# A change to a kernel

A Trainium2 kernel in raw Bass. Each change is traced through the code before it is run; then its result is given, and at the end why.

## The inputs

From the reference program:

~~~python
kernel_name = 'mk_early_fusion_d1_tok_img1024_r4_8d2848'
~~~

The reference program's inputs, by name, type and shape:

~~~text
x: float32 [16, 3, 96, 96]
txt: float32 [16, 128, 256]
L0_tok_W: float32 [768, 256]
L0_tok_b: float32 [256]
L0_tok_cls_token: float32 [1, 1, 256]
L0_attn_W_qkv: float32 [768, 256]
L0_attn_W_o: float32 [256, 256]
L0_ffn_router_w: float32 [256, 8]
L0_ffn_w1: float32 [8, 256, 1024]
L0_ffn_b1: float32 [8, 1024]
L0_ffn_w2: float32 [8, 1024, 256]
L0_ffn_b2: float32 [8, 256]
L0_ffn_gamma: float32 [8, 256]
L0_ffn_beta: float32 [8, 256]
~~~

## The kernel

This version passes the check below. Parts that the changes do not touch are left out, as marked.

~~~python
from contextlib import ExitStack
import numpy as np
import concourse.bass as bass
from concourse import mybir
F32 = mybir.dt.float32
F16 = mybir.dt.float16
BF16 = mybir.dt.bfloat16
I32 = mybir.dt.int32
U32 = mybir.dt.uint32
ALU = mybir.AluOpType
ACT = mybir.ActivationFunctionType
AX = mybir.AxisListType
P = 128
NB, CH, IMG, PATCH = 16, 3, 96, 16
GRID = IMG // PATCH
NPATCH = GRID * GRID
KP = CH * PATCH * PATCH // P
D = 256
KD = D // P
TXT = 128
S = 1 + NPATCH + TXT
SR = S + 1
TAIL = S - P
HEAD = 1 + NPATCH
NH, DK = 16, 16
PAIRS = NH // 2
E, FF = 8, 1024
KF = FF // P
N = NB * S
# ... lines 30 to 33 left out
WSCALE = 64.0
VSCALE = 8.0
# ... lines 36 to 42 left out
def wait_apart(eng, sem, value, stood):
    if not isinstance(value, int):
        value = eng.to_reg(value)
    eng.wait_ge(stood, 1)
    eng.wait_ge(sem, value)
# ... lines 48 to 50 left out
    def __call__(self, ins, alone=False):
# ... lines 52 to 57 left out
def stage_attention(nc, a, wts):
    W1H, W1L, W2H, W2L = wts
    with ExitStack() as ctx:
        sb = lambda n, s, d: ctx.enter_context(nc.sbuf_tensor(n, s, d))
        ps = lambda n, s, d=F32: ctx.enter_context(nc.psum_tensor(n, s, d))
        sem = lambda n: ctx.enter_context(nc.semaphore(n))
        ident = sb("ident", [P, P], F32)
        ident_h = sb("ident_h", [P, P], F16)
        ident_b = sb("ident_b", [P, P], BF16)
        mask_m = sb("mask_m", [P, P], BF16)
        mask_t = sb("mask_t", [P, S], BF16)
        cosT = sb("cosT", [P, 2, DK], F32)
        sinT = sb("sinT", [P, 2, DK], F32)
# ... lines 71 to 73 left out
        wq_h = sb("wq_h", [P, KD, 3 * D], F16)
        wq_l = sb("wq_l", [P, KD, 3 * D], F16)
        wo_h = sb("wo_h", [P, KD, D], F16)
        wo_l = sb("wo_l", [P, KD, D], F16)
        rw = sb("rw", [P, KD, E], F32)
# ... lines 79 to 83 left out
        ve1 = sb("ve1", [P, 2, 1], F32)
        rs1 = sb("rs1", [P, 2, 1], F32)
        xh = sb("xh", [P, KD, 2 * P], F16)
        xl = sb("xl", [P, KD, 2 * P], F16)
        rt1 = sb("rt1", [P, 2, 2 * D], F32)
# ... lines 89 to 96 stand in the diff
        mx_t = sb("mx_t", [P, 8], F32)
        mT_m = sb("mT_m", [2 * PAIRS, P], F16)
# ... lines 99 to 115 stand in the diff
        ve2 = sb("ve2", [P, 2, 1], F32)
        rs2 = sb("rs2", [P, 2, 1], F32)
        XR = sb("XR", [P, 2, 2, XROW], F32)
        lg = sb("lg", [P, 2, E], F32)
        m8 = sb("m8", [P, 2, 8], F32)
# ... lines 121 to 135 left out
        small = PT[:, :, :, :].rearrange("p a j t -> p (a j t)")
        wq32 = small[:, 0:3 * D * KD].rearrange("p (k f) -> p k f", k=KD)
        wo32 = small[:, 3 * D * KD:4 * D * KD].rearrange("p (k f) -> p k f", k=KD)
# ... lines 139 to 146 left out
        A6 = ps("A6", [P, 512])
        A7 = ps("A7", [P, 512])
        AQ = ps("AQ", [P, 2, 512])
        AS = [ps("AS0", [P, 512]), ps("AS1", [P, 512])]
        AT = [ps("AT0", [P, 512]), ps("AT1", [P, 512])]
# ... lines 152 to 159 stand in the diff
        block = ctx.enter_context(nc.Block())
        def await_(eng, name, value):
            if isinstance(value, int) and value <= 0:
                return
            eng.wait_ge(s[name], value)
        def there(b):
            return not isinstance(b, int) or 0 <= b < NB
# ... lines 167 to 177 left out
        def _(sp):
# ... lines 179 to 185 left out
            def load_rows(dst, b, landed):
# ... lines 187 to 189 left out
                sp.dma_start(dst[0:TAIL, 1, :], txt[bass.ds(b * TXT + P - HEAD, TAIL), :]).then_inc(landed, 16)
# ... lines 191 to 196 left out
            def move_maxima(b, par):
                sp.wait_ge(s["mt_ok"], 2 * b + 2)
                rows = QA[48:113:64, par]
                sp.dma_start(rows[:, :, 0:P], mT_m[:, :]).then_inc(s["mrow"], 16)
                for c, (a0, n, gap) in zip((0, 6), TAIL_UNITS):
                    for g in range(2):
                        sp.dma_start(rows[:, a0 + g * gap:a0 + g * gap + n, P:S],
                                     mT_t[c:c + 2 * n, 64 * g:64 * g + TAIL]).then_inc(s["mrow"], 16)
            def store_h2(b):
                sp.wait_ge(s["h2_ok"], b + 1)
                sp.dma_start(a["h2_rows"][bass.ds(b * S, P), :], HR[:, 0, :]).then_inc(s["h2_out"], 16)
                sp.dma_start(a["h2_rows"][bass.ds(b * S + P, TAIL), :], HR[0:TAIL, 1, :]).then_inc(s["h2_out"], 16)
# ... lines 209 to 212 left out
            sp.wait_ge(s["cleared"], 1)
            load_rows(H, 0, s["h_in"])
            load_w1(0)
            def one(b, par):
                if there(b + 1):
                    await_(sp, "xn_ok", b + 1)
                    load_rows(H, b + 1, s["h_in"])
                if there(b) and there(b - 1):
                    await_(sp, "wlo", 2 * b)
# ... lines 222 to 224 left out
                if there(b - 2):
# ... lines 226 to 228 left out
                    await_(sp, "x2_ok", normed)
                    await_(sp, "h2_out", stored)
                    load_rows(HR, b - 2, s["hr_in"])
                if there(b):
                    await_(sp, "wlo", 2 * b + 1)
                    load_w2(b)
                if there(b - 1):
                    move_maxima(b - 1, 1 - par)
            rounds(sp, one)
            sp.wait_ge(s["h2_out"], 32 * NB)
        @block.gpsimd
# ... lines 240 to 248 stand in the diff
                nc.gpsimd.memset(consts[:, i:i + 1], v)
            nc.gpsimd.memset(blk[:, :, 0, :, 48:SLOT], 0.0)
            nc.gpsimd.memset(blk[:, :, 1, :, 48:49], MSCALE)
            nc.gpsimd.memset(blk[:, :, 1, :, 49:SLOT], 0.0).then_inc(s["cleared"], 1)
            pool.wait_ge(s["const_in"], 16 * (len(CONSTS) + 1))
            nc.gpsimd.tensor_copy(dest[:, :, :], route_c[:, 18:22].rearrange("p (a b) -> p a b", a=2)).then_inc(s["ready"], 1)
            pool.wait_ge(s["cleared"], 1)
# ... lines 256 to 258 left out
            def rope(b):
                pool.wait_ge(s["rt_ok"], 3 * b + 3)
                await_(pool, "hi_ok", 4 * b)
                nc.gpsimd.tensor_tensor(rt1[:, :, :], rt1[:, :, :], rt2[:, :, :], ALU.add).then_inc(s["rope_ok"], 1)
            def lows(b):
                pool.wait_ge(s["hi_ok"], 4 * b + 4)
                r = rt1[:, :, :].rearrange("p a (q h d) -> p a q h d", q=2, h=NH)
                for q, slot in ((0, 2), (1, 1)):
                    nc.gpsimd.tensor_tensor(blk[:, :, q, :, slot * DK:(slot + 1) * DK], r[:, :, q],
                                            blk[:, :, q, :, 0:DK], ALU.subtract).then_inc(s["lo_ok"], 1)
            def select(b, units):
                for u in units:
                    a0, n = ST_UNITS[u // 2]
                    wait_apart(pool, s["exp_ok"], 8 * b + u + 1, s["cleared"])
                    v = PT[:, u % 2, a0:a0 + n, 0:P]
                    nc.gpsimd.affine_select(out=v, in_=v, compare_op=ALU.is_ge, fill=0.0, base=0,
                                            pattern=[[0, n], [1, P]], channel_multiplier=-1).then_inc(s["sel_ok"], 1)
            def select_tail(b):
                wait_apart(pool, s["exp_ok"], 8 * b + 8, s["cleared"])
# ... lines 278 to 288 stand in the diff
                nc.gpsimd.tensor_tensor(e1[:, :, :], ed[:, :, :], consts[:, 0:1].rearrange("p (o a) -> p o a", o=1).to_broadcast([P, 2, 1]),
                                        ALU.add).then_inc(s["gate_step"], 1)
                pool.wait_ge(s["gate_step"], 4 * b + 1)
                nc.gpsimd.tensor_tensor(XR[:, :, 0, D:D + 1], e1[:, :, :],
                                        consts[:, 1:2].rearrange("p (o a) -> p o a", o=1).to_broadcast([P, 2, 1]),
                                        ALU.pow).then_inc(s["gate_step"], 1)
                pool.wait_ge(s["gate_step"], 4 * b + 2)
                nc.gpsimd.tensor_tensor(XR[:, :, 1, D:D + 1], XR[:, :, 0, D:D + 1], ed[:, :, :], ALU.mult).then_inc(s["gate_step"], 1)
                step = consts[:, 2:3].rearrange("p (o a) -> p o a", o=1).to_broadcast([P, 2, 2])
                nc.gpsimd.tensor_tensor(dest[:, :, :], dest[:, :, :], step, ALU.add).then_inc(s["gate_step"], 1)
                pool.wait_ge(s["gate_step"], 4 * b + 4)
                nc.gpsimd.tensor_tensor(XR[:, :, :, D + 1:D + 2].rearrange("p a c o -> p a (c o)"), dest[:, :, :],
                                        consts[:, 3:4].rearrange("p (o a) -> p o a", o=1).to_broadcast([P, 2, 2]), ALU.add).then_inc(s["row_ok"], 1)
            def scatter(b):
                wait_apart(pool, s["row_ok"], b + 1, s["cleared"])
                pool.wait_ge(s["x2b_ok"], b + 1)
                pool.wait_ge(s["slot_ok"], b + 1)
                for half, n in ((0, P), (1, TAIL)):
# ... lines 307 to 311 left out
            def one(b, par):
                if there(b + 1) and there(b):
                    rsqrt(ve1, rs1, "rs1_ok", "ve1_ok", b + 1)
                if there(b - 3):
                    rsqrt(ve2, rs2, "rs2_ok", "ve2_ok", b - 3)
                if there(b - 2):
                    select(b - 2, range(6))
# ... lines 319 to 326 stand in the diff
                    gates(b - 3)
                    scatter(b - 3)
            rounds(pool, one)
            pool.wait_ge(s["scattered"], 64 * NB)
        @block.scalar
        def _(act):
            act.dma_start(pw, a["tok_w"].rearrange("(k p) d -> p k d", p=P)).then_inc(s["tokw_in"], 16)
            act.dma_start(pb, a["tok_b"].rearrange("(a d) -> a d", a=1).to_broadcast([P, D])).then_inc(s["tokb_in"], 16)
# ... lines 335 to 337 left out
            nc.scalar.activation(wq_h[:, :, :], wq32, ACT.Copy, scale=WSCALE).then_inc(s["wcv"], 1)
            nc.scalar.activation(wo_h[:, :, :], wo32, ACT.Copy, scale=WSCALE).then_inc(s["wcv"], 1)
            act.wait_ge(s["cleared"], 1)
            act.wait_ge(s["wcv"], 4)
            def x_high(b):
                act.wait_ge(s["xT_ps"], b + 1)
                nc.scalar.activation(xh[:, :, :], A6[:, :].rearrange("p (k t) -> p k t", k=KD), ACT.Copy).then_inc(s["xh_ok"], 1)
# ... lines 345 to 352 stand in the diff
                r = rt1[:, :, :].rearrange("p a (q h d) -> p a q h d", q=2, h=NH)
                for q, slot in ((0, 0), (1, 0), (0, 1), (1, 2)):
                    nc.scalar.activation(blk[:, :, q, :, slot * DK:(slot + 1) * DK], r[:, :, q], ACT.Copy).then_inc(s["hi_ok"], 1)
            def qa_evac(b, par, q):
                for u in range(2):
                    act.wait_ge(s["qa_ps"], 4 * b + 2 * q + u + 1)
                    await_(act, "st_ps", 8 * (b - 1))
                    src = AQ[:, u, :].bitcast(F16)[:, 0:4 * SR].rearrange("p (j t) -> p j t", j=4)[:, :, 0:S]
                    nc.scalar.activation((QA, KA)[q][:, par, 4 * u:4 * u + 4, 0:S], src, ACT.Copy).then_inc(s["qa_ev"], 1)
            def exps(b):
                await_(act, "pv_ps", b)
                u = 0
                for a0, n in ST_UNITS:
                    for odd in range(2):
                        u += 1
                        act.wait_ge(s["st_ps"], 8 * b + u)
                        nc.scalar.activation(PT[:, odd, a0:a0 + n, :],
                                             AT[odd][:, 0:n * S].rearrange("p (j t) -> p j t", j=n),
                                             ACT.Exp, scale=DK ** -0.5).then_inc(s["exp_ok"], 1)
                for odd in range(2):
                    u += 1
                    act.wait_ge(s["st_ps"], 8 * b + u)
# ... lines 375 to 397 stand in the diff
            def logits_copy(b):
                act.wait_ge(s["lg_ps"], b + 1)
                nc.scalar.activation(lg[:, :, :], A7[:, 0:2 * E].rearrange("p (a e) -> p a e", a=2), ACT.Copy).then_inc(s["lgc_ok"], 1)
            def gate_exp(b):
                act.wait_ge(s["df_ok"], b + 1)
                nc.scalar.activation(ed[:, :, :], df[:, :, :], ACT.Exp).then_inc(s["ed_ok"], 1)
            def one(b, par):
# ... lines 405 to 412 left out
                if there(b - 1):
                    w_high(b - 1, 1)
                if there(b - 2):
                    exps(b - 2)
# ... lines 417 to 424 stand in the diff
                    logits_copy(b - 3)
                    gate_exp(b - 3)
                if there(b):
                    w_high(b, 0)
# ... lines 429 to 431 left out
        def _(dve):
            dve.wait_ge(s["wcv"], 2)
            nc.vector.scalar_tensor_tensor(out=wq_l[:, :, :], in0=wq32, scalar=WSCALE, in1=wq_h[:, :, :],
                                           op0=ALU.mult, op1=ALU.subtract).then_inc(s["wcv"], 1)
            nc.vector.scalar_tensor_tensor(out=wo_l[:, :, :], in0=wo32, scalar=WSCALE, in1=wo_h[:, :, :],
                                           op0=ALU.mult, op1=ALU.subtract).then_inc(s["wcv"], 1)
# ... lines 438 to 442 left out
            dve.wait_ge(s["cleared"], 1)
# ... lines 444 to 452 left out
            def normed(src, mv, rs, dst):
                for half in range(2):
                    ins = nc.vector.tensor_scalar(dst[:, half], src[:, half, :], mv[:, half, 0:1], rs[:, half, :],
                                                  ALU.subtract, ALU.mult)
                return ins
            def norm1_stats(b):
                link = Chain(dve, s["norm_step"], b * 2, s["cleared"])
                dve.wait_ge(s["h_in"], 64 * b + 64)
                stats(link, H, st1, mv1, ve1).then_inc(s["ve1_ok"], 1)
            def norm1_apply(b):
                await_(dve, "rope_ok", b)
                dve.wait_ge(s["rs1_ok"], b + 1)
                normed(H, mv1, rs1, xn).then_inc(s["xn_ok"], 1)
            def x_low(b):
                dve.wait_ge(s["xh_ok"], b + 1)
                nc.vector.tensor_tensor(xl[:, :, :], A6[:, :].rearrange("p (k t) -> p k t", k=KD), xh[:, :, :],
                                        ALU.subtract).then_inc(s["xl_ok"], 1)
            def rotate(b):
                dve.wait_ge(s["qk_ps"], 2 * b + 2)
                await_(dve, "lo_ok", 2 * b)
                def heads(v):
                    return v.rearrange("p a (h n two) -> p a h n two", h=2 * NH, two=2)
                def table(v, which):
                    v = v[:, :, :].rearrange("p a (o n two) -> p a o n two", o=1, two=2)[:, :, :, :, which]
                    return v.to_broadcast([P, 2, 2 * NH, DK // 2])
                cs = cosT[:, :, :].rearrange("p a (o n) -> p a o n", o=1).to_broadcast([P, 2, 2 * NH, DK])
                nc.vector.tensor_tensor(rt1[:, :, :].rearrange("p a (h n) -> p a h n", n=DK),
                                        AQ[:, :, :].rearrange("p a (h n) -> p a h n", n=DK), cs, ALU.mult).then_inc(s["rt_ok"], 1)
                for even in range(2):
                    nc.vector.tensor_tensor(heads(rt2[:, :, :])[:, :, :, :, even], heads(AQ[:, :, :])[:, :, :, :, 1 - even],
                                            table(sinT, even), ALU.mult).then_inc(s["rt_ok"], 1)
            def maxima(b):
                u = 0
                for r in range(2):
                    for odd in range(2):
                        u += 1
                        dve.wait_ge(s["s_ps"], 8 * b + u)
                        nc.vector.tensor_reduce(mx_m[:, odd, 4 * r:4 * r + 4],
                                                AS[odd][:, :].rearrange("p (j t) -> p j t", j=4), AX.X, ALU.max).then_inc(s["s_max"], 1)
                for c0, (a0, n, gap) in zip((0, 6), TAIL_UNITS):
                    for odd in range(2):
                        u += 1
# ... lines 495 to 508 stand in the diff
                nc.vector.tensor_scalar(mT_t[:, :], AS[0][0:8, P:2 * P], -1.0 / MSCALE, None, ALU.mult).then_inc(s["mt_ok"], 1)
            def w_low(b, which):
                dve.wait_ge(s["whi"], 2 * b + which + 1)
                n, high, low = ((1, W1H, W1L), (4, W2H, W2L))[which]
                nc.vector.scalar_tensor_tensor(out=low[:, bass.ds(b * n, n), :], in0=stg[:, :].rearrange("p (a f) -> p a f", a=n),
                                               scalar=WSCALE, in1=high[:, bass.ds(b * n, n), :],
                                               op0=ALU.mult, op1=ALU.subtract).then_inc(s["wlo"], 1)
# ... lines 516 to 534 stand in the diff
                nc.vector.scalar_tensor_tensor(out=HR[:, :, :], in0=A7[:, :].rearrange("p (a t) -> p a t", a=2),
                                               scalar=1.0 / WSCALE, in1=HR[:, :, :], op0=ALU.mult, op1=ALU.add).then_inc(s["h2_ok"], 1)
                dve.wait_ge(s["h2_ok"], b + 1)
                stats(link, HR, st2, mv2, ve2).then_inc(s["ve2_ok"], 1)
            def norm2_apply(b):
                await_(dve, "scattered", 64 * b)
                dve.wait_ge(s["rs2_ok"], b + 1)
                normed(HR, mv2, rs2, XR[:, :, 0, 0:D]).then_inc(s["x2_ok"], 1)
            def choose(b, link):
                wait_apart(dve, s["lgc_ok"], b + 1, s["cleared"])
# ... lines 545 to 550 left out
                nc.vector.tensor_tensor(df[:, :, :], m8[:, :, 1:2], m8[:, :, 0:1], ALU.subtract).then_inc(s["df_ok"], 1)
                link(nc.vector.tensor_tensor(idf[:, :, :], i8[:, :, 0:2],
                                             route_c[:, 16:18].rearrange("p (a o) -> p a o", o=1).to_broadcast([P, 2, 2]), ALU.add))
# ... lines 554 to 562 left out
            def place(b, link):
                dve.wait_ge(s["rk_ps"], b + 1)
                link(nc.vector.tensor_tensor(rkb[:, :, :], A7[:, 32:32 + 2 * E].rearrange("p (a e) -> p a e", a=2),
                                             route_c[:, 8:16].rearrange("p (o e) -> p o e", o=1).to_broadcast([P, 2, E]), ALU.add))
                for c in range(2):
                    ins = nc.vector.tensor_tensor(prod[:, :, c, :], onehot[:, :, c, :], rkb[:, :, :], ALU.mult)
# ... lines 569 to 573 left out
            def one(b, par):
                link = Chain(dve, s["route_step"], (b - 3) * RS, s["cleared"])
# ... lines 576 to 582 left out
                    norm1_stats(b + 1)
                if there(b - 3):
                    residual(b - 3, link)
                    norm2_apply(b - 3)
                if there(b):
# ... lines 588 to 595 stand in the diff
                    choose(b - 3, link)
                if there(b):
# ... lines 598 to 605 stand in the diff
                if there(b - 2):
                    o_norm(b - 2)
            rounds(dve, one)
            nc.vector.tensor_copy(a["total"][:, :], run[:, 0, :])
        @block.tensor
        def _(pe):
            mm = nc.tensor.matmul
            pe.wait_ge(s["tokw_in"], 16)
            for k in range(KP):
                pe.wait_ge(patch_in[k], 16)
                for t, (r0, n) in enumerate(tok_tiles):
                    ins = mm(acc[t][0:n, :], pt[:, k, r0:r0 + n], pw[:, k, :], start=(k == 0), stop=(k == KP - 1))
# ... lines 618 to 621 left out
            pe.wait_ge(s["cleared"], 1)
            def three(out, xh_, xl_, wh_, wl_, start, stop):
                mm(out, xh_, wh_, start=start, stop=False)
                mm(out, xh_, wl_, start=False, stop=False)
                return mm(out, xl_, wh_, start=False, stop=stop)
            def turn(dst, src, done):
                for k in range(KD):
                    for half in range(2):
                        ins = nc.tensor.transpose(dst[:, k * 2 * P + half * P:k * 2 * P + half * P + P],
                                                  src[:, half, k * P:(k + 1) * P], ident[:, :])
# ... lines 632 to 638 stand in the diff
                    pe.wait_ge(s["xl_ok"], b + 1)
                    await_(pe, "qa_ev", 4 * b)
                for k in range(KD):
                    t = slice(half * P, half * P + P)
                    ins = three(AQ[:, half, :], xh[:, k, t], xl[:, k, t], wq_h[:, k, 0:2 * D], wq_l[:, k, 0:2 * D],
                                k == 0, k == KD - 1)
                ins.then_inc(s["qk_ps"], 1)
            def project_v(b):
                for half in range(2):
                    for k in range(KD):
                        t = slice(half * P, half * P + P)
                        ins = three(A6[:, half * D:(half + 1) * D], xh[:, k, t], xl[:, k, t],
                                    wq_h[:, k, 2 * D:3 * D], wq_l[:, k, 2 * D:3 * D], k == 0, k == KD - 1)
                ins.then_inc(s["v_ps"], 1)
            def qa_turn(b, q):
                if q == 0:
                    pe.wait_ge(s["lo_ok"], 2 * b + 2)
                else:
                    pe.wait_ge(s["qa_ev"], 4 * b + 2)
                for u in (2 * q, 2 * q + 1):
                    j0 = 4 * (u % 2)
                    out = AQ[:, u % 2, :].bitcast(F16)
                    for j in range(4):
                        for half, n in ((0, P), (1, TAIL)):
                            src = blk[0:n, half, q, 2 * (j0 + j):2 * (j0 + j) + 2, :].rearrange("p h d -> p (h d)")
                            ins = nc.tensor.transpose(out[:, j * SR + half * P:j * SR + half * P + n], src, ident_h[0:n, 0:n])
                    ins.then_inc(s["qa_ps"], 1)
            def wait_bank(b, u):
                await_(pe, "s_max", 8 * b + (u - 2))
            def scores(b, par):
                pe.wait_ge(s["qa_ev"], 4 * b + 4)
                await_(pe, "mt_ok", 2 * b)
                u = 0
                for r in range(2):
                    for odd in range(2):
                        u += 1
                        wait_bank(b, u)
                        mm(AS[odd][:, :].rearrange("p (j t) -> p j t", j=4), ident_b[:, :],
                           mask_m[:, :].rearrange("p (j t) -> p j t", j=1).to_broadcast([P, 4, P]), start=True, stop=False,
                           skip_group_check=True)
                        rows = slice(64 * odd, 64 * odd + 64)
                        for j in range(4):
                            ins = mm(AS[odd][:, j * P:(j + 1) * P], QA[rows, par, 4 * r + j, 0:P], KA[rows, par, 4 * r + j, 0:P],
                                     start=False, stop=(j == 3), skip_group_check=True)
                        ins.then_inc(s["s_ps"], 1)
                for a0, n, gap in TAIL_UNITS:
                    for odd in range(2):
                        u += 1
                        wait_bank(b, u)
                        mm(AS[odd][:, 0:n * S].rearrange("p (j t) -> p j t", j=n), ident_b[:, :],
                           mask_t[:, :].rearrange("p (j t) -> p j t", j=1).to_broadcast([P, n, S]),
                           start=True, stop=False, skip_group_check=True)
                        rows = slice(64 * odd, 64 * odd + 64)
                        for g in range(2):
                            for j in range(n):
                                jj = a0 + g * gap + j
                                ins = mm(AS[odd][64 * g:64 * g + TAIL, j * S:(j + 1) * S], QA[rows, par, jj, P:S],
                                         KA[rows, par, jj, 0:S], start=False, stop=True, skip_group_check=True)
                        ins.then_inc(s["s_ps"], 1)
            def maxima_turn(b):
                pe.wait_ge(s["s_max"], 8 * b + 8)
                nc.tensor.transpose(AS[0][0:2 * PAIRS, 0:P], mx_m[:, :, :].rearrange("p a j -> p (a j)"), ident[:, :])
                nc.tensor.transpose(AS[0][0:8, P:2 * P], mx_t[:, :], ident[:, :]).then_inc(s["mt_ps"], 1)
            def scores_turned(b, par, units):
                for u in units:
                    odd = u % 2
                    rows = slice(64 * odd, 64 * odd + 64)
# ... lines 706 to 712 stand in the diff
                        for j in range(n):
                            ins = mm(AT[odd][:, j * S:(j + 1) * S], KA[rows, par, a0 + j, 0:P], QA[rows, par, a0 + j, 0:S],
                                     start=True, stop=True, skip_group_check=True)
                    else:
                        for j in range(PAIRS):
                            ins = mm(AT[odd][0:TAIL, j * TAIL:(j + 1) * TAIL], KA[rows, par, j, P:S], QA[rows, par, j, P:S],
# ... lines 719 to 751 stand in the diff
                        t = slice(half * P, half * P + P)
                        ins = three(A7[:, half * D:(half + 1) * D], oh[:, k, t], ol[:, k, t], wo_h[:, k, :], wo_l[:, k, :],
                                    k == 0, k == KD - 1)
                ins.then_inc(s["pj_ps"], 1)
            def x2_turn(b):
                pe.wait_ge(s["x2_ok"], b + 1)
                turn(A7, XR[:, :, 0, 0:D], "x2t_ps")
            def logits(b):
                pe.wait_ge(s["x2t_ok"], b + 1)
                for half in range(2):
                    for k in range(KD):
                        ins = mm(A7[:, half * E:(half + 1) * E], x2T[:, k, half * P:(half + 1) * P], rw[:, k, :],
                                 start=(k == 0), stop=(k == KD - 1))
                ins.then_inc(s["lg_ps"], 1)
            def ranks(b):
                pe.wait_ge(s["cnt_ok"], b + 1)
                for half in range(2):
                    out = A7[:, 32 + half * E:32 + (half + 1) * E]
                    mm(out, upper[:, :], cnt[:, half, :], start=True, stop=False)
                    ins = mm(out, ones_b[:, 0:1].to_broadcast([P, P]), runb[:, half, :], start=False, stop=True)
                ins.then_inc(s["rk_ps"], 1)
            def one(b, par):
                if there(b - 1):
                    qa_turn(b - 1, 0)
                if there(b):
# ... lines 777 to 784 stand in the diff
                    scores_turned(b - 2, par, (0, 1))
                if there(b - 3):
                    project(b - 3)
                if there(b - 2):
                    scores_turned(b - 2, par, (2, 3))
# ... lines 790 to 799 left out
                if there(b - 1):
                    scores(b - 1, 1 - par)
                if there(b - 3):
                    logits(b - 3)
                if there(b - 1):
# ... lines 805 to 811 stand in the diff
RING = 4
FB = 2
def stage_experts(nc, a, wts):
    W1H, W1L, W2H, W2L = wts
    with ExitStack() as ctx:
        sb = lambda n, s, d: ctx.enter_context(nc.sbuf_tensor(n, s, d))
# ... lines 818 to 839 left out
        xh = sb("xh2", [P, 2, KD, TR], F16)
        xl = sb("xl2", [P, 2, KD, TR], F16)
        hf = sb("hf", [P, KF, TR], F32)
        hh = sb("hh", [P, 2, KF, TR], F16)
        hl = sb("hl", [P, 2, KF, TR], F16)
# ... lines 845 to 855 left out
        XT = [ctx.enter_context(nc.psum_tensor(f"XT{i}", [P, KD, TR], F32)) for i in range(2)]
# ... lines 857 to 873 left out
        def there(t):
            return not isinstance(t, int) or 0 <= t < TILES
        def await_(eng, sem_, value):
            if isinstance(value, int) and value <= 0:
                return
            eng.wait_ge(sem_, value)
# ... lines 880 to 883 left out
        def two_halves(rows):
            return rows.rearrange("(h p) c -> p h c", p=P)
        pads = pad[:, :].rearrange("p (h c) -> p h c", h=1).to_broadcast([P, 2, XROW])
# ... lines 887 to 891 left out
        def _(sp):
# ... lines 893 to 900 left out
            def load(t, c):
# ... lines 902 to 905 left out
                await_(sp, s["xt_ps"], free)
                await_(sp, s["gd_ok"], free)
                await_(sp, s["xb_ok"], free)
# ... lines 909 to 914 left out
        def _(pe):
            mm = nc.tensor.matmul
            pe.wait_ge(s["pad_ok"], 1)
            mm(XT[0][:, 0, 0:E], ones[:, :], a["total"][:, :], start=True, stop=True).then_inc(s["tot_ps"], 1)
            pe.wait_ge(s["c_in"], 16 * 4)
            pe.wait_ge(s["tab"], 1)
            def turn(t, c):
                x_arrived(pe, t, c)
                await_(pe, s["xl_ok"], t - 1)
                for k in range(KD):
                    for half in range(2):
                        ins = nc.tensor.transpose(XT[c % 2][:, k, half * P:(half + 1) * P], X[:, c, half, k * P:(k + 1) * P], ident[:, :])
                ins.then_inc(s["xt_ps"], 1)
            def up(t, c, e):
                par = c % 2
                pe.wait_ge(s["xl_ok"], t + 1)
                for bank in range(KF // FB):
                    await_(pe, s["h_ok"], (t - 1) * (KF // FB) + bank + 1)
                    for f in range(FB):
                        for k in range(KD):
                            off = k * FF + (bank * FB + f) * P
                            wh = W1H[:, :, :].rearrange("p a f -> p (a f)")[:, bass.ds(e * (KD * FF) + off, P)]
                            wl = W1L[:, :, :].rearrange("p a f -> p (a f)")[:, bass.ds(e * (KD * FF) + off, P)]
                            out = HP[bank][:, f, :]
                            mm(out, wh, xh[:, par, k, :], start=(k == 0), stop=False)
                            mm(out, wh, xl[:, par, k, :], start=False, stop=False)
                            ins = mm(out, wl, xh[:, par, k, :], start=False, stop=(k == KD - 1))
                    ins.then_inc(s["h_ps"], 1)
            def down(t, c, e):
                par = c % 2
                await_(pe, s["r_ok"], t - 1)
                for half in range(2):
                    rows = slice(half * P, (half + 1) * P)
                    for f in range(KF):
                        if half == 0 and f % FB == 0:
                            pe.wait_ge(s["hl_ok"], (KF // FB) * t + f // FB + 1)
                        wh = W2H[:, :, :].rearrange("p a f -> p (a f)")[:, bass.ds(e * (KF * D) + f * D, D)]
                        wl = W2L[:, :, :].rearrange("p a f -> p (a f)")[:, bass.ds(e * (KF * D) + f * D, D)]
                        mm(OP[par][:, half, :], hh[:, par, f, rows], wh, start=(f == 0), stop=False)
                        mm(OP[par][:, half, :], hh[:, par, f, rows], wl, start=False, stop=False)
                        ins = mm(OP[par][:, half, :], hl[:, par, f, rows], wh, start=False, stop=(f == KF - 1))
# ... lines 956 to 972 left out
        def _(act):
# ... lines 974 to 976 left out
            for dst, n in ((b2s, "b2"), (gam, "gamma"), (bet, "beta")):
                act.dma_start(dst[:, :, :].rearrange("p e d -> p (e d)"),
                              a[n].rearrange("(o e) d -> o (e d)", o=1).to_broadcast([P, E * D])).then_inc(s["params_in"], 16)
            act.wait_ge(s["tab"], 1)
            def x_high(t, c):
                act.wait_ge(s["xt_ps"], t + 1)
                await_(act, s["h_ps"], (KF // FB) * (t - 1))
                nc.scalar.activation(xh[:, c % 2], XT[c % 2][:, :, :], ACT.Copy).then_inc(s["xh_ok"], 1)
            def gelu(t, c, bank, e):
                n = (KF // FB) * t + bank + 1
                act.wait_ge(s["h_ps"], n)
                await_(act, s["hl_ok"], n - KF // FB)
# ... lines 989 to 992 left out
            def gelu_high(t, c, bank):
                if bank == 0:
                    await_(act, s["o_ps"], t - 1)
                act.wait_ge(s["h_ok"], (KF // FB) * t + bank + 1)
                f = slice(FB * bank, FB * bank + FB)
                nc.scalar.activation(hh[:, c % 2, f, :], hf[:, f, :], ACT.Copy).then_inc(s["hh_ok"], 1)
# ... lines 999 to 1009 left out
        def _(dve):
# ... lines 1011 to 1043 left out
            def x_low(t, c):
                dve.wait_ge(s["xh_ok"], t + 1)
                nc.vector.tensor_tensor(xl[:, c % 2], XT[c % 2][:, :, :], xh[:, c % 2],
                                        ALU.subtract).then_inc(s["xl_ok"], 1)
                x_arrived(dve, t, c)
                await_(dve, s["y_ok"], t - (RING - 1))
                nc.vector.tensor_copy(gd[:, c], X[:, c, :, D:D + 2]).then_inc(s["gd_ok"], 1)
            def gelu_low(t, c, banks):
                for bank in banks:
                    f = slice(FB * bank, FB * bank + FB)
                    dve.wait_ge(s["hh_ok"], (KF // FB) * t + bank + 1)
                    nc.vector.tensor_tensor(hl[:, c % 2, f, :], hf[:, f, :], hh[:, c % 2, f, :], ALU.subtract).then_inc(s["hl_ok"], 1)
            CH = 3
            def residual(t, c, link):
                dve.wait_ge(s["o_ps"], t + 1)
                dve.wait_ge(s["xb_ok"], t + 1)
                nc.vector.scalar_tensor_tensor(out=r[:, :, :], in0=OP[c % 2][:, :, :], scalar=1.0 / WSCALE, in1=xb[:, c % 2],
                                               op0=ALU.mult, op1=ALU.add).then_inc(s["r_ok"], 1)
# ... lines 1062 to 1069 left out
            def normed(t, c, link):
                dve.wait_ge(s["rs_ok"], t + 1)
                link(nc.vector.tensor_tensor(rg[:, :, :], rs[:, :, :], gd[:, c, :, 0:1], ALU.mult))
                await_(dve, s["y_ok"], t)
# ... lines 1074 to 1077 left out
                await_(dve, y_out[c % 2], 32 * (t // 2) if isinstance(t, int) else (t - c % 2) * 16)
# ... lines 1079 to 1106 left out
        def _(pool):
# ... lines 1108 to 1114 left out
            def biased(t, c):
                e = expert_of(pool, t)
                x_arrived(pool, t, c)
                await_(pool, s["r_ok"], t - 1)
# ... lines 1119 to 1128 left out
            def scaled(t):
                e = expert_of(pool, t)
                pool.wait_ge(s["nrm_ok"], t + 1)
                nc.gpsimd.tensor_tensor(nrm[:, :, :], nrm[:, :, :], of_expert(gam, e), ALU.mult).then_inc(s["scaled_ok"], 1)
# ... lines 1133 to 1150 left out
        sb = lambda n, s, d: ctx.enter_context(nc.sbuf_tensor(n, s, d))
# ... lines 1152 to 1213 left out
    for half, n in ((0, P), (1, TAIL)):
# ... lines 1215 to 1226 left out
    for half in range(2):
# ... lines 1228 to 1265 left out
~~~

## The check

Each version is built for the chip and then run in the instruction-level simulator with its race detector on. The run must end, and the outputs must be finite and agree with the reference within bounds. A version can fail by a data race, a semaphore race, a deadlock, NaN or inf, wrong values, a read of memory that it has not written, or a refusal by the build. The simulator fills memory that was never written with NaN and refuses most reads of bytes that still belong to an earlier tile.

## Change 1, to the kernel above

~~~diff
--- before.py
+++ after.py
@@ -89,8 +89,8 @@
         rt2 = sb("rt2", [P, 2, 2 * D], F32)
         xn = rt2[:, :, 0:D]
         blk = sb("blk", [P, 2, 2, NH, SLOT], F16)
-        VH = sb("VH", [P, 2, 2, NH, DK + 1], F16)
-        VL = sb("VL", [P, 2, 2, NH, DK + 1], F16)
+        VZ = sb("VZ", [P, 2, 2, NH, 2 * DK], F32)
+        onesZ = sb("onesZ", [P, 2, 2 * DK], F32)
         QA = sb("QA", [P, 2, PAIRS, SR], F16)
         KA = sb("KA", [P, 2, PAIRS, SR], F16)
         mx_m = sb("mx_m", [P, 2, PAIRS], F32)
@@ -99,17 +99,10 @@
         mT_t = sb("mT_t", [8, P], F16)
         PT = sb("PT", [P, 2, PAIRS, S], F32)
         PTt = sb("PTt", [P, 2, PAIRS, TAIL], F32)
-        PH = sb("PH", [P, 2, PAIRS, S], F16)
-        PL = PT[:, :, :, :].rearrange("p a j t -> p (a j t)").bitcast(F16)\
-            .rearrange("p (a j t two) -> p a j t two", a=2, j=PAIRS, two=2)[:, :, :, :, 0]
-        PLt = PTt[:, :, :, :].rearrange("p a j t -> p (a j t)").bitcast(F16)\
-            .rearrange("p (a j t two) -> p a j t two", a=2, j=PAIRS, two=2)[:, :, :, :, 0]
-        PHt = sb("PHt", [P, 2, PAIRS, TAIL], F16)
-        rec = sb("rec", [P, 2, NH], F32)
-        On = sb("On", [P, 2, D], F32)
+        oT = sb("oT", [P, KD, S], F32)
         ohl = sb("ohl", [P, 2, KD, 2 * P], F16)
         oh, ol = ohl[:, 0], ohl[:, 1]
-        x2T = ohl[:, :, :, :].rearrange("p a k t -> p (a k t)").bitcast(F32).rearrange("p (k t) -> p k t", k=KD)
+        x2T = sb("x2T", [P, KD, 2 * P], F32)
         HR = sb("HR", [P, 2, D], F32)
         st2 = sb("st2", [P, 2, 6], F32)
         mv2 = sb("mv2", [P, 2, 2], F32)
@@ -152,8 +145,8 @@
         acc = [A7[:, 0:D], AQ[:, 0, 0:D], AQ[:, 1, 0:D], AS[0][:, 0:D], AS[1][:, 0:D]]
         names = ("tokw_in tokb_in emb_mm emb_ok pe_out const_in qwo_in h_in hr_in wst cleared ready wcv whi wlo "
                  "ve1_ok rs1_ok xn_ok xT_ps xh_ok xl_ok qk_ps v_ps v_ok rt_ok rope_ok hi_ok lo_ok "
-                 "qa_ps qa_ev s_ps s_max mt_ps mt_ok mrow st_ps exp_ok sel_ok ph_ok pl_ok pl_odd_ok vl_ok pv_ps on_ok "
-                 "ot_ps oh_ok ol_ok pj_ps h2_ok h2_out gate_step lgc_ok ve2_ok rs2_ok x2_ok x2b_ok x2t_ps x2t_ok "
+                 "qa_ps qa_ev s_ps s_max mt_ps mt_ok mrow st_ps exp_ok sel_ok pv_ps rc_ok on_ok "
+                 "oh_ok ol_ok pj_ps h2_ok h2_out gate_step lgc_ok ve2_ok rs2_ok x2_ok x2b_ok x2t_ps x2t_ok "
                  "lg_ps df_ok ed_ok cnt_ok rk_ps slot_ok row_ok scattered norm_step route_step").split()
         s = {n: sem(n) for n in names}
         patch_in = [sem(f"patch_in{k}") for k in range(KP)]
@@ -240,9 +233,12 @@
         def _(pool):
             nc.gpsimd.memset(H[:, 1, :], 0.0)
             nc.gpsimd.memset(HR[:, 1, :], 0.0)
-            nc.gpsimd.memset(On[:, 1, :], 0.0)
-            nc.gpsimd.memset(VH[:, :, :, :, DK:DK + 1], VSCALE)
-            nc.gpsimd.memset(VL[:, :, :, :, DK:DK + 1], 0.0)
+            nc.gpsimd.memset(ohl[:, :, :, S:2 * P], 0.0)
+            nc.gpsimd.memset(VZ[:, :, :, 0:NH:2, DK:2 * DK], 0.0)
+            nc.gpsimd.memset(VZ[:, :, :, 1:NH:2, 0:DK], 0.0)
+            for odd in range(2):
+                nc.gpsimd.memset(onesZ[:, odd, odd * DK:(odd + 1) * DK], 1.0)
+                nc.gpsimd.memset(onesZ[:, odd, (1 - odd) * DK:(2 - odd) * DK], 0.0)
             nc.gpsimd.memset(run[:, :, :], 0.0)
             nc.gpsimd.memset(mhalf[:, :, :], -0.5)
             for i, v in enumerate((1.0, -1.0, 2.0 * S, 0.0)):
@@ -278,11 +274,6 @@
                 v = PTt[0:TAIL, :, :, :].rearrange("p a j t -> p (a j) t")
                 nc.gpsimd.affine_select(out=v, in_=v, compare_op=ALU.is_ge, fill=0.0, base=0,
                                         pattern=[[0, 2 * PAIRS], [1, TAIL]], channel_multiplier=-1).then_inc(s["sel_ok"], 1)
-            def weights_low(b):
-                pool.wait_ge(s["ph_ok"], 3 * b + 2)
-                nc.gpsimd.tensor_tensor(PL[:, 1], PT[:, 1], PH[:, 1], ALU.subtract).then_inc(s["pl_odd_ok"], 1)
-                pool.wait_ge(s["ph_ok"], 3 * b + 3)
-                nc.gpsimd.tensor_tensor(PLt[0:TAIL], PTt[0:TAIL], PHt[0:TAIL], ALU.subtract).then_inc(s["pl_odd_ok"], 1)
             def gates(b):
                 pool.wait_ge(s["ed_ok"], b + 1)
                 await_(pool, "scattered", 64 * b)
@@ -319,8 +310,6 @@
                     select_tail(b - 2)
                 if there(b):
                     rope(b)
-                if there(b - 2):
-                    weights_low(b - 2)
                 if there(b):
                     lows(b)
                 if there(b - 3):
@@ -345,8 +334,10 @@
             def v_copy(b, par):
                 act.wait_ge(s["v_ps"], b + 1)
                 await_(act, "pv_ps", b - 1)
-                nc.scalar.activation(VH[:, par, :, :, 0:DK], A6[:, :].rearrange("p (a h d) -> p a h d", a=2, h=NH),
-                                     ACT.Copy, scale=VSCALE / WSCALE).then_inc(s["v_ok"], 1)
+                v = A6[:, :].rearrange("p (a h d) -> p a h d", a=2, h=NH)
+                for odd in range(2):
+                    nc.scalar.activation(VZ[:, par, :, odd:NH:2, odd * DK:(odd + 1) * DK], v[:, :, odd:NH:2, :],
+                                         ACT.Copy, scale=1.0 / WSCALE).then_inc(s["v_ok"], 1)
             def highs(b):
                 act.wait_ge(s["rope_ok"], b + 1)
                 await_(act, "qa_ps", 4 * b)
@@ -375,23 +366,18 @@
                     nc.scalar.activation(PTt[0:TAIL, odd, :, :],
                                          AT[odd][0:TAIL, 0:PAIRS * TAIL].rearrange("p (j t) -> p j t", j=PAIRS),
                                          ACT.Exp, scale=DK ** -0.5).then_inc(s["exp_ok"], 1)
-            def weights_high(b):
-                for odd in range(2):
-                    act.wait_ge(s["sel_ok"], 7 * b + 5 + odd)
-                    nc.scalar.activation(PH[:, odd], PT[:, odd], ACT.Copy).then_inc(s["ph_ok"], 1)
-                act.wait_ge(s["sel_ok"], 7 * b + 7)
-                nc.scalar.activation(PHt[0:TAIL], PTt[0:TAIL], ACT.Copy).then_inc(s["ph_ok"], 1)
             def w_high(b, which):
                 act.wait_ge(s["wst"], 32 * b + 16 * which + 16)
                 n, high = ((1, W1H), (4, W2H))[which]
                 nc.scalar.activation(high[:, bass.ds(b * n, n), :], stg[:, :].rearrange("p (a f) -> p a f", a=n),
                                      ACT.Copy, scale=WSCALE).then_inc(s["whi"], 1)
             def o_high(b):
-                act.wait_ge(s["ot_ps"], b + 1)
-                nc.scalar.activation(oh, A7[:, :].rearrange("p (k t) -> p k t", k=KD), ACT.Copy).then_inc(s["oh_ok"], 1)
+                act.wait_ge(s["on_ok"], b + 1)
+                await_(act, "pj_ps", b)
+                nc.scalar.activation(oh[:, :, 0:S], oT[:, :, :], ACT.Copy).then_inc(s["oh_ok"], 1)
             def x2_turned(b):
                 act.wait_ge(s["x2t_ps"], b + 1)
-                nc.scalar.activation(x2T, A7[:, :].rearrange("p (k t) -> p k t", k=KD), ACT.Copy).then_inc(s["x2t_ok"], 1)
+                nc.scalar.activation(x2T[:, :, :], A7[:, :].rearrange("p (k t) -> p k t", k=KD), ACT.Copy).then_inc(s["x2t_ok"], 1)
             def x2_copy(b):
                 act.wait_ge(s["x2_ok"], b + 1)
                 nc.scalar.activation(XR[:, :, 1, 0:D], XR[:, :, 0, 0:D], ACT.Copy).then_inc(s["x2b_ok"], 1)
@@ -417,8 +403,6 @@
                 if there(b - 3):
                     x2_turned(b - 3)
                     x2_copy(b - 3)
-                if there(b - 2):
-                    weights_high(b - 2)
                 if there(b):
                     highs(b)
                 if there(b - 3):
@@ -495,14 +479,6 @@
                         dve.wait_ge(s["s_ps"], 8 * b + u)
                         nc.vector.tensor_reduce(mx_t[:, c0 + odd * n:c0 + odd * n + n],
                                                 AS[odd][:, 0:n * S].rearrange("p (j t) -> p j t", j=n), AX.X, ALU.max).then_inc(s["s_max"], 1)
-            def weights_low(b):
-                dve.wait_ge(s["ph_ok"], 3 * b + 1)
-                nc.vector.tensor_tensor(PL[:, 0], PT[:, 0], PH[:, 0], ALU.subtract).then_inc(s["pl_ok"], 1)
-            def v_low(b, par):
-                dve.wait_ge(s["v_ok"], b + 1)
-                nc.vector.scalar_tensor_tensor(out=VL[:, par, :, :, 0:DK], in0=A6[:, :].rearrange("p (a h d) -> p a h d", a=2, h=NH),
-                                               scalar=VSCALE / WSCALE, in1=VH[:, par, :, :, 0:DK],
-                                               op0=ALU.mult, op1=ALU.subtract).then_inc(s["vl_ok"], 1)
             def maxima_turned(b):
                 dve.wait_ge(s["mt_ps"], b + 1)
                 nc.vector.tensor_scalar(mT_m[:, :], AS[0][0:2 * PAIRS, 0:P], -1.0 / MSCALE, None, ALU.mult).then_inc(s["mt_ok"], 1)
@@ -516,19 +492,15 @@
             RS = 11
             def o_norm(b):
                 dve.wait_ge(s["pv_ps"], b + 1)
-                await_(dve, "ot_ps", b)
-                sums = [AT[half][:, 0:NH * (DK + 1)].rearrange("p (h d) -> p h d", h=NH) for half in range(2)]
-                nc.vector.reciprocal(rec[:, 0, :], sums[0][:, :, DK]).then_inc(s["on_ok"], 1)
-                nc.vector.reciprocal(rec[0:TAIL, 1, :], sums[1][0:TAIL, :, DK]).then_inc(s["on_ok"], 1)
-                dve.wait_ge(s["on_ok"], 4 * b + 2)
-                for half, n in ((0, P), (1, TAIL)):
-                    nc.vector.tensor_tensor(On[0:n, half, :].rearrange("p (h d) -> p h d", h=NH), sums[half][0:n, :, 0:DK],
-                                            rec[0:n, half, :].rearrange("p (h a) -> p h a", a=1).to_broadcast([n, NH, DK]),
-                                            ALU.mult).then_inc(s["on_ok"], 1)
+                await_(dve, "oh_ok", b)
+                await_(dve, "ol_ok", b)
+                both = [bank[:, 0:KD * S].rearrange("p (k t) -> p k t", k=KD) for bank in AT]
+                nc.vector.reciprocal(oT[:, :, :], both[1]).then_inc(s["rc_ok"], 1)
+                dve.wait_ge(s["rc_ok"], b + 1)
+                nc.vector.tensor_tensor(oT[:, :, :], both[0], oT[:, :, :], ALU.mult).then_inc(s["on_ok"], 1)
             def o_low(b):
                 dve.wait_ge(s["oh_ok"], b + 1)
-                nc.vector.tensor_tensor(ol, A7[:, :].rearrange("p (k t) -> p k t", k=KD), oh,
-                                        ALU.subtract).then_inc(s["ol_ok"], 1)
+                nc.vector.tensor_tensor(ol[:, :, 0:S], oT[:, :, :], oh[:, :, 0:S], ALU.subtract).then_inc(s["ol_ok"], 1)
             def residual(b, link):
                 dve.wait_ge(s["pj_ps"], b + 1)
                 dve.wait_ge(s["hr_in"], 64 * b + 64)
@@ -588,8 +560,6 @@
                     rotate(b)
                 if there(b - 1):
                     maxima(b - 1)
-                if there(b - 2):
-                    weights_low(b - 2)
                 if there(b + 1) and there(b):
                     norm1_apply(b + 1)
                 if there(b - 3):
@@ -598,8 +568,6 @@
                     w_low(b, 0)
                 if there(b - 1):
                     maxima_turned(b - 1)
-                if there(b):
-                    v_low(b, par)
                 if there(b - 3):
                     place(b - 3, link)
                     assert link.n == RS, link.n
@@ -632,7 +600,7 @@
                 ins.then_inc(s[done], 1)
             def x_turn(b):
                 pe.wait_ge(s["xn_ok"], b + 1)
-                await_(pe, "vl_ok", b)
+                await_(pe, "v_ok", 2 * b)
                 turn(A6, xn, "xT_ps")
             def project_qk(b, half):
                 if half == 0:
@@ -706,7 +674,7 @@
                     if u >= 2:
                         wait_apart(pe, s["exp_ok"], 8 * b + u - 1, s["cleared"])
                     elif u == 0:
-                        await_(pe, "on_ok", 4 * b)
+                        await_(pe, "on_ok", b)
                         wait_apart(pe, s["mrow"], 80 * b + 80, s["cleared"])
                     if u < 6:
                         a0, n = ST_UNITS[u // 2]
@@ -719,33 +687,28 @@
                                      start=True, stop=True, skip_group_check=True)
                     ins.then_inc(s["st_ps"], 1)
             def values(b, par):
-                w = DK + 1
-                pe.wait_ge(s["vl_ok"], b + 1)
-                for odd in range(2):
-                    pe.wait_ge(*((s["pl_ok"], b + 1), (s["pl_odd_ok"], 2 * b + 1))[odd])
-                    for h in range(odd, NH, 2):
-                        wh, wl = PH[:, odd, h // 2, 0:P], PL[:, odd, h // 2, 0:P]
-                        out = AT[0][:, h * w:(h + 1) * w]
-                        mm(out, wh, VH[:, par, 0, h, :], start=True, stop=False, skip_group_check=True)
-                        mm(out, wh, VL[:, par, 0, h, :], start=False, stop=False, skip_group_check=True)
-                        mm(out, wl, VH[:, par, 0, h, :], start=False, stop=True, skip_group_check=True)
-            def values_tail(b, par):
-                w = DK + 1
-                pe.wait_ge(s["pl_odd_ok"], 2 * b + 2)
-                for h in range(NH):
-                    odd, j = h % 2, h // 2
-                    out = AT[1][0:TAIL, h * w:(h + 1) * w]
-                    for n, wh, wl, half in ((P, PH[:, odd, j, P:S], PL[:, odd, j, P:S], 0),
-                                            (TAIL, PHt[0:TAIL, odd, j, :], PLt[0:TAIL, odd, j, :], 1)):
-                        mm(out, wh, VH[0:n, par, half, h, :], start=(half == 0), stop=False, skip_group_check=True)
-                        mm(out, wh, VL[0:n, par, half, h, :], start=False, stop=False, skip_group_check=True)
-                        ins = mm(out, wl, VH[0:n, par, half, h, :], start=False, stop=(half == 1), skip_group_check=True)
+                pe.wait_ge(s["v_ok"], 2 * b + 2)
+                for c in range(2):
+                    pe.wait_ge(s["sel_ok"], 7 * b + (4, 6)[c])
+                    for odd in range(2):
+                        for what in range(2):
+                            for j in range(4 * c, 4 * c + 4):
+                                rows = slice(32 * (j % 4), 32 * (j % 4) + 32)
+                                weights = (VZ[:, par, 0, 2 * j + odd, :], onesZ[:, odd, :])[what]
+                                mm(AT[what][rows, c * S:(c + 1) * S], weights, PT[:, odd, j, :],
+                                   start=(c == 0 and odd == 0), stop=False, skip_group_check=True)
+                pe.wait_ge(s["sel_ok"], 7 * b + 7)
+                for c in range(2):
+                    for odd in range(2):
+                        for what in range(2):
+                            for j in range(4 * c, 4 * c + 4):
+                                rows = slice(32 * (j % 4), 32 * (j % 4) + 32)
+                                weights = (VZ[0:TAIL, par, 1, 2 * j + odd, :], onesZ[0:TAIL, odd, :])[what]
+                                ins = mm(AT[what][rows, c * S + P:(c + 1) * S], weights, PTt[0:TAIL, odd, j, :],
+                                         start=False, stop=(c == 1 and odd == 1), skip_group_check=True)
                 ins.then_inc(s["pv_ps"], 1)
-            def o_turn(b):
-                pe.wait_ge(s["on_ok"], 4 * b + 4)
+            def project(b):
                 await_(pe, "slot_ok", b)
-                turn(A7, On, "ot_ps")
-            def project(b):
                 pe.wait_ge(s["ol_ok"], b + 1)
                 for half in range(2):
                     for k in range(KD):
@@ -777,8 +740,6 @@
                     x_turn(b)
                 if there(b - 1):
                     qa_turn(b - 1, 1)
-                if there(b - 3):
-                    o_turn(b - 3)
                 if there(b):
                     project_qk(b, 0)
                 if there(b - 2):
@@ -805,7 +766,6 @@
                     maxima_turn(b - 1)
                 if there(b - 2):
                     values(b - 2, par)
-                    values_tail(b - 2, par)
                 if there(b - 3):
                     ranks(b - 3)
             rounds(pe, one)
~~~

### Trace

1. The diff in order.
 - Buffers: `VH`/`VL` (F16) become `VZ` [P,2,2,16,32] F32 and `onesZ` [P,2,32] F32. `PH`, `PL`, `PLt`, `PHt`, `rec` and `On` go. `oT` [P,2,165] F32 arrives, and `x2T` leaves `ohl` for its own buffer.
 - Names: ph/pl/pl_odd/vl/ot semaphores go and `rc_ok` arrives.
 - Pool: memsets of the `ohl` pad, `VZ` zeros and `onesZ`; `weights_low` goes.
 - ACT: `v_copy` makes two increments, `weights_high` goes, `o_high` reads `oT`, `x2_turned` writes the new `x2T`.
 - DVE: `weights_low` and `v_low` go; `o_norm` and `o_low` are rewritten.
 - PE: `x_turn` waits on `v_ok`, unit 0 on `on_ok` b, `values` is rewritten on banks AT[0]/AT[1], `values_tail` and `o_turn` go, `project` takes the `slot_ok` wait.

2. Space. Added: 8192+256+1320+2048 = 11816 B. Removed: 4352+5280+1184+128+2048 = 12992 B. The total shrinks.

3. Initialised bytes. `v_copy` fills columns 0:16 of even heads and 16:32 of odd heads. The memsets fill the complement (`0:NH:2, DK:2*DK` and `1:NH:2, 0:DK`). For odd=1 the `onesZ` zeros go to 0:16 and ones to 16:32. `oh`/`ol` columns 165:256 are zeroed, and `project` reads up to 256. These memsets precede the `cleared` increment on the Pool queue, and ACT and PE wait for `cleared`. All reads are covered.

4. Matmul shapes. `VZ[:, par, 0, 2*j+odd, :]` is 128x32, `PT[:, odd, j, :]` is 128x165, and the output is 32 partitions starting at 0, 32, 64 or 96, columns c*165 to c*165+165. Both operands are fp32 and 330 columns fit one bank of 512. The tail uses K=37 from partition 0 and columns c*165+128 onward. Legal.

5. Could the start flags lose a sum? `start=(c == 0 and odd == 0)` fires once for each quadrant and bank. The Trainium skill's PSUM page has such a start clear the bits of the whole bank on the written quadrant only. So c=0 odd=0 overwrites and odd=1 adds. Then c=1 odd=0 finds columns 165:330 clear and overwrites, and odd=1 adds. The tail adds on set bits. In each quadrant only one j belongs to each c, so no second start hits a running group. The sums are right.

6. Values. Row 32*(j%4)+16*odd+d with k=c is feature 16*(2j+odd)+d, the order `wo_h` expects. AT[0] holds the numerator and AT[1] the denominator on every row. The scale 1/WSCALE gives plain v. `reciprocal` covers 128 partitions and 330 written columns. `rc_ok` b+1 orders it before the multiply, which has one PSUM input. The arithmetic closes.

7. Counts. `v_ok`: two for each image, so `x_turn(b)` waits 2b and `values` waits 2b+2. `on_ok`: one for each image, `o_high` b+1, unit 0 waits b. `sel_ok`: seven for each image. With banks of 512 and S=165, units hold 3, 3 and 2 pairs. Pairs 0-3 need units u=0..3, that is 7b+4. Pairs 4-7 need u=4,5, that is 7b+6. The tail is 7b+7. Data of PT and PTt is ready at each wait.

8. Reuse of `oT`, `ohl`, `x2T`. `o_norm(b)` awaits `oh_ok` b and `ol_ok` b, the two readers of `oT`. `o_high` awaits `pj_ps` b, and `o_low` follows through `oh_ok` b+1, so the previous projection has read `ohl`. `x2_turned(b)` waits `x2t_ps` b+1, issued on PE after `logits(b-1)`. `A7` is guarded by `slot_ok` b, moved from `o_turn`. `o_high(b-3)` needs `o_norm(b-3)`, which ends the previous DVE round, so no cycle appears.

9. Is AT free when `values` starts? The score units alternate banks: u=6 is in AT[0][0:37, 0:296] and u=7 in AT[1][0:37, 0:296]. ACT reads them with the last two `exps` activations, which raise `exp_ok` to 8b+7 and 8b+8. PE's unit 7 waits only for `8*b + u - 1` = 8b+6. `values` then waits `v_ok` and `sel_ok` 7b+4. Pool's `select` for u=3 waits `exp_ok` 8b+4. So neither wait covers the reads ending in 8b+7 and 8b+8, yet the first matmul writes AT[0] rows 0:32, columns 0:165, with start=True. `what=1` does the same in AT[1].

10. Did the earlier code have this order? Yes: `values` waited `pl_ok`, fed by `ph_ok`, raised by `weights_high(b-2)`, which stood after `exps(b-2)` on ACT. The skill's PSUM page calls the ScalarE queue strict FIFO. Removing that block removed that edge.

11. Does another edge replace it? In a round with b-3 present, PE runs `logits(b-3)` before `values(b-2)`. It waits `x2t_ok` (b-3)+1, raised by `x2_turned(b-3)`, placed after `exps(b-2)` on ACT. Rounds b=3 to b=17 are therefore covered.

12. Round b=2 has no b-3, and `values(0)` runs.
 - Its `v_ok` >= 2 comes from `v_copy(0)`, an older image.
 - `scores(1)` waits `qa_ev` 8, `mt_ok` 2 and `s_max`. The `qa_ev` increments must precede `exps(0)` on ACT, because PE's `project_qk(2, 0)` waits for 8 of them before it issues the scores that `exps(0)` reads.
 - `maxima_turn(1)` waits `s_max` 16, from DVE `maxima(1)`. Before it DVE has `rotate(2)`, which needs `lo_ok` 4 (image 1) and `qk_ps` 6, with no edge from the last exps.
 - Pool's `rope(2)` follows `select_tail(0)`, but it reaches DVE only in `norm1_apply(3)`, after `maxima(1)`.
 - PE lines 790 to 799 are left out. They hold the calls between the score units and `scores`. Of the printed functions that could stand there, `x2_turn` is absent at b=2, and `project_qk`, `project_v` and `scores_turned` wait for nothing later than `exp_ok` 6 of image 0.
 So ACT's reads of units 6 and 7 and PE's c=0 writes to the same banks and rows are unordered.

13. Would the wait before c=1 help? `sel_ok` 6 needs `exp_ok` 6, still below 7. Only `sel_ok` 7, through `exp_ok` 8, orders the reads, and it precedes only the tail matmuls, after the damage.

14. Ranking. The AT overlap for image 0 is the one fault found. In time, the exps probably finish well before `scores(1)` and its maxima do, so the numbers may come out right; what is missing is an ordering, which the race detector looks for. Deadlock, values and uninitialised reads closed above. The remaining doubt is an edge in the omitted lines. The forecast is a data race on AT[0]/AT[1] between the last two exp reads and the first `values(0)` matmuls.

Verdict before the run: it fails with a data race (chance of passing: 30 in 100).

### Result

The version failed with a data race.

~~~text
PsumBankConflict: PSUM bank conflict (core 0): PE WRITE(AT0) and the earlier Activation READ(AT0) both use PSUM bank 6, partitions 0-31, and nothing orders them: the earlier instruction is Activation instruction #40 and engine PE is only synchronized with Activation instructions through #39.
Prior Instruction I-900 : ACT Activation wait:S[st_ps]>=7 out=[dt.float32@PTt_set:[[592, 37], [1, 296]]] in=[dt.float32@AT0_set:[[512, 37], [1, 296]], 0, 0.25, 0] func=ActivationFunctionType.Exp  update:S[exp_ok]++1
Current Instruction I-2429 :  PE Matmult wait:S[sel_ok]>=4 out=[dt.float32@AT0_set:[[512, 32], [1, 165]]] in=[dt.float32@PT_set:[[2640, 128], [1, 165]], dt.float32@VZ_set:[[2048, 128], [1, 32]]] start_tensor_calc=True stop_tensor_calc=False tile_size=(128, 32) tile_position=(0, 0) 
~~~

## Trying a fix

Steps 9 to 12 found this fault. The message's `st_ps` 7 read of `AT0` is unit 6 of image 0 in `exps`. The matmul waiting on `sel_ok` 4 is the first of `values(0)`. PE sees Activation through #39; the read is #40. A first wait on `sel_ok` 7b+7 covers both banks.

~~~diff
--- before.py
+++ after.py
@@ -689,6 +689,6 @@
             def values(b, par):
                 pe.wait_ge(s["v_ok"], 2 * b + 2)
+                pe.wait_ge(s["sel_ok"], 7 * b + 7)
                 for c in range(2):
-                    pe.wait_ge(s["sel_ok"], 7 * b + (4, 6)[c])
                     for odd in range(2):
                         for what in range(2):
@@ -698,5 +698,4 @@
                                 mm(AT[what][rows, c * S:(c + 1) * S], weights, PT[:, odd, j, :],
                                    start=(c == 0 and odd == 0), stop=False, skip_group_check=True)
-                pe.wait_ge(s["sel_ok"], 7 * b + 7)
                 for c in range(2):
                     for odd in range(2):
~~~

`select_tail` waits for `exp_ok` 8b+8 before it raises `sel_ok` to 7b+7, so every matmul of `values` now follows both last exp reads of AT[0] and AT[1]. The wait already stood inside `values`, and no earlier matmul there feeds Pool or ACT before `pv_ps`, so moving it forward adds no cycle. No count or buffer changes. A second fault hidden behind image 0, or in left-out lines, is the remaining risk. Chance of passing: 86 in 100.

The patched version passed the check.

The run confirms that `sel_ok` 7b+7 before the first matmul removes the conflict and leaves no other failure in the check; the patched version was not run on a chip. The patch adds more order than needed: the matmuls of pairs 0-7 now also wait for the remaining masks, tail included. That overlap is given up. A wait on `exp_ok` 8b+8 before the loop, with the `sel_ok` waits left where the change had them, would order the two reads and keep that overlap.

## Why change 1 failed

The deciding rule is in the Trainium skill's PSUM page: accesses by two engines to one bank and quadrant must be ordered, reads included. In the passing kernel `weights_high` stood after `exps` on ACT, and `values` waited on `pl_ok`, which needs `ph_ok`. That page has a real overlap raise `PSUM_COLLISION` on the chip. Whether the accesses would meet in time is unclear, since `scores(1)` and `maxima_turn(1)` lie between.

The trace in hindsight. Step 9 decided it, and steps 10, 11 and 13 hold. One detail of step 12 is false: it calls `v_copy(0)` "an older image", but it serves image 0, the same image as `values(0)`. It still adds no order after the exps: `x_turn(1)` waits for its `v_ok` 2 on PE before `scores_turned(0)` issues the scores that `exps(0)` reads. Step 12 rested in part on the left-out calls in PE's `one`; the message settles that doubt for the access it names. Step 14's guess that the exps finish in time was not tested. AT[1] has the same fault, and the moved wait of the patched version covers it too.

To carry over. When a change deletes a stage between two users of a buffer or PSUM bank, list the orderings its semaphores carried by queue order, and recheck them in every pipeline round, the first and the last included, where some stages' waits are absent.
